# A change to a kernel

A Trainium2 kernel in raw Bass. Each change is traced through the code before it is run; then its result is given, and at the end why.

## The inputs

From the reference program:

~~~python
kernel_name = 'mk_metaformer_d4_conv_nchw512_r4_8f98a1'
~~~

The reference program's inputs, by name, type and shape:

~~~text
x: float32 [2, 128, 48, 48]
L0_conv_gn_w: float32 [128]
L0_conv_gn_b: float32 [128]
L0_conv_qkv_w: float32 [384, 128, 3, 3]
L0_conv_qkv_b: float32 [384]
L0_conv_scale: float32 [8]
L0_conv_out_w: float32 [128, 128, 3, 3]
L0_conv_out_b: float32 [128]
L0_ffn_gate_w: float32 [128, 8]
L0_ffn_w1: float32 [8, 128, 512]
L0_ffn_b1: float32 [8, 512]
L0_ffn_w2: float32 [8, 512, 128]
L0_ffn_b2: float32 [8, 128]
L0_ffn_ln_g: float32 [128]
L0_ffn_ln_b: float32 [128]
L1_conv_Wq: float32 [16, 128]
L1_conv_bq: float32 [16]
L1_conv_Wk: float32 [16, 128]
L1_conv_bk: float32 [16]
L1_conv_Wv: float32 [128, 128]
L1_conv_bv: float32 [128]
L1_ffn_Wr: float32 [128, 8]
L1_ffn_br: float32 [8]
L1_ffn_W1: float32 [8, 128, 512]
L1_ffn_b1: float32 [8, 512]
L1_ffn_W2: float32 [8, 512, 128]
L1_ffn_b2: float32 [8, 128]
L2_conv_conv_w: float32 [32, 128, 1, 1]
L2_conv_conv_b: float32 [32]
L2_conv_conv_k_w: float32 [1, 2, 1, 1]
L2_conv_conv_k_b: float32 [1]
L2_conv_conv_k2_w: float32 [1, 2, 1, 1]
L2_conv_conv_k2_b: float32 [1]
L2_conv_conv_kernel_w: float32 [25, 1, 1, 1]
L2_conv_conv_kernel_b: float32 [25]
L2_conv_conv_kernel2_w: float32 [9, 1, 1, 1]
L2_conv_conv_kernel2_b: float32 [9]
L2_conv_adap_bias: float32 [32]
L2_conv_atrous_bias: float32 [32]
L2_conv_fuse_w: float32 [128, 64, 1, 1]
L2_conv_fuse_b: float32 [128]
L2_ffn_weight: float32 [128, 128]
L2_ffn_bias: float32 [128]
L3_conv_dw_w: float32 [128, 1, 3, 3]
L3_conv_dw_b: float32 [128]
L3_conv_bn1_g: float32 [128]
L3_conv_bn1_b: float32 [128]
L3_conv_bn1_m: float32 [128]
L3_conv_bn1_v: float32 [128]
L3_conv_pw_w: float32 [128, 128, 1, 1]
L3_conv_pw_b: float32 [128]
L3_conv_bn2_g: float32 [128]
L3_conv_bn2_b: float32 [128]
L3_conv_bn2_m: float32 [128]
L3_conv_bn2_v: float32 [128]
L3_ffn_router_w: float32 [128, 8]
L3_ffn_w1: float32 [8, 128, 256]
L3_ffn_w2: float32 [8, 256, 128]
L3_ffn_w3: float32 [8, 128, 256]
~~~

## The kernel

This version passes the check below. Parts that the changes do not touch are left out, as marked.

~~~python
import concourse.bass as bass
from concourse import mybir
from concourse.alu_op_type import AluOpType as ALU
from contextlib import ExitStack, contextmanager
F32 = mybir.dt.float32
F32R = mybir.dt.float32r
BF16 = mybir.dt.bfloat16
I32 = mybir.dt.int32
ACT = mybir.ActivationFunctionType
AX = mybir.AxisListType
ds = bass.ds
B, C, H, W = 2, 128, 48, 48
ROWS = B * H
TR = 8
T = TR * W
NT = ROWS // TR
TB = H // TR
NTOK = ROWS * W
NC = NTOK // 128
CH = T // 128
PW = W + 2
PF = W + 4
PK = W + 6
NH, DH = 8, 16
E = 8
QB = 8
WIN = QB + 6
KH = WIN * WIN // 2
NBLK = H // QB
# ... lines 30 to 32 left out
ROW = C + 4
# ... lines 34 to 36 left out
class Chain:
    def __init__(self, engine, semaphore):
        self.engine, self.semaphore, self.count = engine, semaphore, 0
    def __call__(self, instruction):
        self.count += 1
        instruction.then_inc(self.semaphore, 1)
        self.engine.wait_ge(self.semaphore, self.count)
# ... lines 44 to 67 left out
class Stage:
    def __init__(self, nc, name):
        self.nc, self.name, self.sems, self.ctx = nc, name, [], ExitStack()
    def sb(self, name, shape, dt=F32):
        return self.ctx.enter_context(self.nc.sbuf_tensor(f"{self.name}_{name}", shape, dt))
    def ps(self, name, shape=(128, 512), dt=F32):
        return self.ctx.enter_context(self.nc.psum_tensor(f"{self.name}_{name}", list(shape), dt))
    def sem(self, name):
# ... lines 76 to 85 left out
def rows48(ap):
    return ap.rearrange("p (r w) -> p r w", w=W)
# ... lines 88 to 93 left out
def layer_norm(nc, P, name, X, eps, out, second=None, loads=(), gate=None):
    outputs = 2 if second else 1
    with Stage(nc, name) as s:
        rows = s.sb("rows", [128, NC, C])
# ... lines 98 to 100 left out
        scale = [s.sb(f"scale{m}", [128, NC]) for m in range(outputs)]
        shift = [s.sb(f"shift{m}", [128, NC]) for m in range(outputs)]
        normed = [[s.sb(f"normed{m}{u}", [128, CH, C]) for u in range(2)] for m in range(outputs)]
        turned = [s.ps(f"turned{u}") for u in range(2)]
        back = [[s.ps(f"back{m}{u}") for u in range(2)] for m in range(outputs)]
        rows_turned, copied, measured, step, root_in, root_out, scale_ready = map(
            s.sem, ("rows_turned", "copied", "measured", "step", "root_in", "root_out", "scale_ready"))
        normed_ready, turned_back, stored = ([s.sem(f"{n}{m}") for m in range(outputs)] for n in ("normed_ready", "turned_back", "stored"))
        with nc.Block() as block:
            @block.sync
            def _(sp):
                for target, source, arrived in loads:
                    sp.dma_start(target, source).then_inc(arrived, 16)
            @block.tensor
            def _(pe):
# ... lines 116 to 134 left out
                if gate:
                    pe.wait_ge(stored[outputs - 1], NT)
# ... lines 137 to 139 left out
            def _(act):
                act.preload_act_table(ACT.Sqrt)
                for t in range(NT):
                    act.wait_ge(rows_turned, t + 1)
                    act.activation(rows[:, t * CH:(t + 1) * CH, :].rearrange("p n c -> p (n c)"), turned[t % 2][:, 0:T], ACT.Copy).then_inc(copied, 1)
# ... lines 145 to 149 left out
                for t in range(NT):
                    if second:
                        if t >= 2:
                            act.wait_ge(turned_back[1], t - 1)
                        for j in range(CH):
                            n = t * CH + j
                            last = act.activation(normed[1][t % 2][:, j, :], rows[:, n, :], ACT.Identity, bias=shift[1][:, n:n + 1], scale=scale[1][:, n:n + 1])
                        last.then_inc(normed_ready[1], 1)
                    act.wait_ge(turned_back[0], t + 1)
                    act.activation(out[:, t * TR:(t + 1) * TR, :], rows48(back[0][t % 2][:, 0:T]), ACT.Copy).then_inc(stored[0], 1)
            @block.vector
            def _(dve):
                link = Chain(dve, step)
                for t in range(NT):
                    dve.wait_ge(copied, t + 1)
                    for n in range(t * CH, (t + 1) * CH):
                        last = dve.bn_stats(stats[:, n, :], rows[:, n, :])
# ... lines 167 to 169 left out
                link(dve.tensor_tensor(apart[:, :], stats[:, :, 1], stats[:, :, 4], ALU.subtract))
# ... lines 171 to 181 left out
                link(dve.tensor_copy(scale[0][:, :], rstd[0][:, :]))
                if second:
                    link(dve.tensor_tensor(scale[1][:, :], rstd[0][:, :], rstd[1][:, :], ALU.mult))
                for m in range(outputs):
                    link(dve.scalar_tensor_tensor(shift[m][:, :], total[:, :], -0.5, scale[m][:, :], ALU.mult, ALU.mult))
                dve.sem_inc(scale_ready, 1)
                for t in range(NT):
                    if t >= 2:
                        dve.wait_ge(turned_back[0], t - 1)
                    for j in range(CH):
                        n = t * CH + j
                        last = dve.tensor_scalar(normed[0][t % 2][:, j, :], rows[:, n, :], scale[0][:, n:n + 1], shift[0][:, n:n + 1], ALU.mult, ALU.add)
                    last.then_inc(normed_ready[0], 1)
                    if second:
# ... lines 196 to 202 stand in the diff
        square = s.sb("square", [128, B])
        group = s.sb("group", [128, B, 2])
# ... lines 205 to 216 stand in the diff
                for b in range(B):
                    for t in range(TB):
                        last = dve.bn_stats(stats[:, b, t, :], XN[:, b * H + t * TR:b * H + (t + 1) * TR, :].rearrange("p r w -> p (r w)"))
                link(last)
                for b in range(B):
                    last = dve.bn_aggr(moments[:, b, :], stats[:, b, :, :].rearrange("p t s -> p (t s)"))
                link(last)
                link(dve.tensor_tensor(square[:, :], moments[:, :, 0], moments[:, :, 0], ALU.mult))
                dve.tensor_tensor(moments[:, :, 1], moments[:, :, 1], square[:, :], ALU.add).then_inc(moments_ready, 1)
                dve.wait_ge(grouped_ready, 1)
                link(dve.tensor_copy(group[:, :, :].rearrange("p b s -> p (b s)"), grouped[:, 0:2 * B]))
                link(dve.tensor_tensor(square[:, :], group[:, :, 0], group[:, :, 0], ALU.mult))
                link(dve.tensor_tensor(var[:, :], group[:, :, 1], square[:, :], ALU.subtract))
                link(dve.tensor_scalar(shifted[:, :], var[:, :], 1e-5, None, ALU.add))
                dve.reciprocal(inv[:, :], shifted[:, :]).then_inc(inv_ready, 1)
                dve.wait_ge(rstd_ready, 1)
                link(dve.tensor_scalar(gain[:, :], rstd[:, :], P("gn_w"), None, ALU.mult))
# ... lines 234 to 241 stand in the diff
                pe.matmul(grouped[:, 0:2 * B], P("group_mean"), moments[:, :, :].rearrange("p b s -> p (b s)"),
# ... lines 243 to 255 stand in the diff
        inv = s.sb("inv", [128, 2, NC, NH])
        factor = s.sb("factor", [128, 2, NC, NH])
        spread = [s.sb(f"spread{m}", [128, CH, NH, DH]) for m in range(2)]
        conv = [s.ps(f"conv{c}") for c in range(3)]
        heads = [s.ps(f"heads{m}") for m in range(2)]
        bcast = [s.ps(f"bcast{m}") for m in range(2)]
        conv_ready, conv_used, evacuated, squared, squares_used, zeroed = map(
            s.sem, ("conv_ready", "conv_used", "evacuated", "squared", "squares_used", "zeroed"))
        step, inv_ready, factor_ready, spread_ready, turned, scaled = map(
            s.sem, ("step", "inv_ready", "factor_ready", "spread_ready", "turned", "scaled"))
        def in_key_image(image, b, i):
            return image[:, ds(b * PK + i * TR + 3, TR), 3:3 + W]
        with nc.Block() as block:
            @block.gpsimd
            def _(pool):
                pool.memset(KP[:, :, :], 0.0).then_inc(zeroed, 1)
# ... lines 272 to 294 stand in the diff
                        pe.wait_ge(scaled, t * 2 + m + 1)
                        for j in range(CH):
                            last = pe.transpose(bcast[m][:, j * 128:(j + 1) * 128],
                                                spread[m][:, j, :, :].rearrange("p h d -> p (h d)"), P("identity"))
                        last.then_inc(turned, 1)
            @block.scalar
            def _(act):
                act.preload_act_table(ACT.Sqrt)
                act.sem_inc(conv_used, 3)
                act.wait_ge(zeroed, 2)
                with act.Fori(0, B) as b, act.Fori(0, TB) as i:
                    t = b * TB + i
                    for c, target in enumerate((tile(Q, t), in_key_image(KP, b, i), in_key_image(VP, b, i))):
                        act.wait_ge(conv_ready, t * 3 + c + 1)
                        act.activation(target, rows48(conv[c][:, 0:T]), ACT.Identity, bias=P("qkv_b", first=c, width=1)).then_inc(conv_used, 1)
                act.wait_ge(inv_ready, 1)
# ... lines 311 to 313 left out
                act.sem_inc(turned, 2)
                with act.Fori(0, NT) as t:
                    for m in range(2):
                        act.wait_ge(turned, t * 2 + m + 1)
                        act.activation(spread[m][:, :, :, :].rearrange("p c h d -> p (c h) d"),
                                       along(factor[:, m, ds(t * CH, CH), :].rearrange("p n h -> p (n h)"), DH), ACT.Copy).then_inc(spread_ready, 1)
            @block.vector
            def _(dve):
                link = Chain(dve, step)
                with dve.Fori(0, B) as b, dve.Fori(0, TB) as i:
                    t = b * TB + i
                    dve.wait_ge(conv_used, t * 3 + 2 + 3)
                    dve.wait_ge(squares_used, t + 1)
                    dve.tensor_tensor(squares[0][:, :, :], tile(Q, t), tile(Q, t), ALU.mult)
                    dve.tensor_tensor(squares[1][:, :, :], in_key_image(KP, b, i), in_key_image(KP, b, i), ALU.mult).then_inc(squared, 1)
                dve.wait_ge(squares_used, NT + 1)
# ... lines 330 to 333 left out
                scale = P("scale").rearrange("p (a h) -> p a h", a=1).broadcast_to([128, 2 * NC, NH])
                flat = inv[:, :, :, :].rearrange("p m n h -> p (m n) h")
                dve.tensor_tensor(flat, flat, scale, ALU.mult).then_inc(inv_ready, 1)
                dve.sem_inc(scaled, 2)
                dve.wait_ge(zeroed, 2)
                with dve.Fori(0, B) as b, dve.Fori(0, TB) as i:
                    t = b * TB + i
                    dve.wait_ge(turned, t * 2 + 1 + 2)
                    dve.tensor_tensor(tile(Q, t), tile(Q, t), rows48(bcast[0][:, 0:T]), ALU.mult).then_inc(scaled, 1)
                    dve.wait_ge(turned, t * 2 + 2 + 2)
                    dve.tensor_tensor(in_key_image(KP, b, i), in_key_image(KP, b, i), rows48(bcast[1][:, 0:T]), ALU.mult).then_inc(scaled, 1)
def neighbourhood(nc, P, Q, KP, VP, mask_dram, query_dram, OP):
    BLOCKS = B * NBLK * NBLK
    PAIRS = NH // 2
    NQ = QB * QB
    with Stage(nc, "na") as s:
        mask_all = s.sb("mask_all", [1 + 2 * QB, NBLK * NBLK, 2 * KH], BF16)
        query_side = s.sb("query_side", [1 + 2 * QB, NH, NQ], BF16)
# ... lines 352 to 363 left out
        loaded, prepared, staged, queries_ready = map(s.sem, ("loaded", "prepared", "staged", "queries_ready"))
        scored, exped, v_turned, v_ready, mixed_ready, inv_ready, normed_ready, o_turned, o_stored = map(
            s.sem, ("scored", "exped", "v_turned", "v_ready", "mixed_ready", "inv_ready", "normed_ready", "o_turned", "o_stored"))
        def block_rows(engine, body, apart):
            for b in range(B):
                first, last = 0, NBLK
                if apart == b * NBLK:
                    body(b, 0)
                    first = 1
                if apart == b * NBLK + NBLK - 1:
                    last = NBLK - 1
                with engine.Fori(first, last) as by:
                    body(b, by)
                if last < NBLK:
                    body(b, last)
        with nc.Block() as block:
            @block.sync
            def _(sp):
                sp.dma_start(mask_all[:, :, :], mask_dram).then_inc(loaded, 16)
# ... lines 383 to 388 stand in the diff
                pool.wait_ge(loaded, 32)
                def stage(b, by):
                    for bx in range(NBLK):
                        n, u = (b * NBLK + by) * NBLK + bx, bx % 2
                        pool.wait_ge(scored, n + 1)
                        row = ds(b * PK + by * QB, WIN)
                        pool.tensor_copy(keys[u][:, :, :], KP[:, row, bx * QB:bx * QB + WIN])
                        pool.tensor_copy(mask[u][:, :], mask_all[:, ds(by * NBLK + bx, 1), :].rearrange("p a k -> p (a k)"))
                        pool.tensor_copy(values[u][:, :, :], VP[:, row, bx * QB:bx * QB + WIN]).then_inc(staged, 1)
                block_rows(pool, stage, None)
            @block.vector
            def _(dve):
                def mask_queries(b, by, bx):
                    n, u = (b * NBLK + by) * NBLK + bx, bx % 2
                    dve.wait_ge(scored, n + 1)
                    patch = Q[:, ds(b * H + by * QB, QB), bx * QB:(bx + 1) * QB]
# ... lines 405 to 413 left out
                def normalise(n, u):
# ... lines 415 to 417 left out
                    for s_ in range(2):
                        part = slice(s_ * NQ, (s_ + 1) * NQ)
                        last = dve.reciprocal(inv[u][part, :], mix[part, :, s_, DH])
                    last.then_inc(inv_ready, 1)
                    dve.wait_ge(inv_ready, n + 1)
                    for s_ in range(2):
                        part = slice(s_ * NQ, (s_ + 1) * NQ)
                        last = dve.tensor_tensor(normed[u][part, :, s_, :], mix[part, :, s_, 0:DH], along(inv[u][part, :], DH), ALU.mult)
                    last.then_inc(normed_ready, 1)
                dve.sem_inc(v_ready, 1)
# ... lines 428 to 434 stand in the diff
                        mask_queries(b, by, bx)
                        if not isinstance(n, int) or n >= 1:
                            place_values(n - 1, 1 - u)
                        if not isinstance(n, int) or n >= 2:
                            normalise(n - 2, u)
                block_rows(dve, body, 0)
                place_values(BLOCKS - 1, 1)
                normalise(BLOCKS - 2, 0)
                normalise(BLOCKS - 1, 1)
            @block.scalar
            def _(act):
# ... lines 446 to 450 left out
                act.sem_inc(exped, FREE)
                act.sem_inc(o_stored, 1)
                exponentiate(0, 0)
                exponentiate(1, 1)
                def body(b, by):
                    for bx in range(NBLK):
# ... lines 457 to 460 left out
                        act.activation(OP[:, ds(b * PW + by * QB + 1, QB), 1 + bx * QB:1 + (bx + 1) * QB],
                                       turned_o[:, 0:NQ].rearrange("c (y x) -> c y x", x=QB), ACT.Copy).then_inc(o_stored, 1)
                block_rows(act, body, B * NBLK - 1)
            @block.tensor
            def _(pe):
# ... lines 466 to 495 left out
                pe.sem_inc(scored, FREE)
                pe.sem_inc(mixed_ready, FREE)
                pe.sem_inc(o_turned, FREE)
                pe.wait_ge(loaded, 32)
                pe.wait_ge(prepared, 4)
# ... lines 501 to 513 left out
def out_conv(nc, P, OP, wout, XN, X):
    with Stage(nc, "oc") as s:
        conv = [s.ps(f"conv{u}") for u in range(2)]
        conv_ready, conv_used, summed = map(s.sem, ("conv_ready", "conv_used", "summed"))
        with nc.Block() as block:
            @block.gpsimd
            def _(pool):
                pool.tensor_tensor(X[:, :, :], X[:, :, :], XN[:, :, :], ALU.add).then_inc(summed, 1)
            @block.tensor
            def _(pe):
                with pe.Fori(0, B) as b, pe.Fori(0, TB // 2) as i:
                    for u in range(2):
                        t = b * TB + i * 2 + u
                        pe.wait_ge(conv_used, t + 1)
                        for tap in range(9):
                            last = pe.matmul(rows48(conv[u][:, 0:T]), wout[:, tap, :],
                                             OP[:, ds(b * PW + (i * 2 + u) * TR + tap // 3, TR), tap % 3:tap % 3 + W],
                                             start=tap == 0, stop=tap == 8)
                        last.then_inc(conv_ready, 1)
            @block.vector
            def _(dve):
                dve.sem_inc(conv_used, FREE)
                dve.wait_ge(summed, 1)
                with dve.Fori(0, NT // 2) as i:
                    for u in range(2):
                        t = i * 2 + u
                        dve.wait_ge(conv_ready, t + 1)
                        dve.scalar_tensor_tensor(tile(X, t), rows48(conv[u][:, 0:T]), P("out_b"), tile(X, t), ALU.add, ALU.add).then_inc(conv_used, 1)
def prefix(link, dve, a, b, out, length, at):
    source, target, step = a, b, 1
    while step < length:
# ... lines 545 to 547 left out
        source, target, step = to, source, step * 2
def dispatch(nc, P, name, XF, logits_ps, bias, top, renormalise, tokens, token_of, target_of, second_of, expert_codes):
# ... lines 550 to 552 left out
    with Stage(nc, name) as s:
        logits, shifted, expo, probs, left, near, counted, other, before, place = (
            s.sb(n, [128, NC, E]) for n in ("logits", "shifted", "expo", "probs", "left", "near", "counted", "other", "before", "place"))
# ... lines 556 to 568 left out
        rows = s.sb("rows", [128, NC, ROW])
        within, totals, found = s.ps("within"), s.ps("totals"), s.ps("found")
        turned = [s.ps(f"turned{u}") for u in range(2)]
        step, exp_in, exp_out, picked, ranked, rows_turned, rows_copied, gates_ready, written = map(
            s.sem, ("step", "exp_in", "exp_out", "picked", "ranked", "rows_turned", "rows_copied", "gates_ready", "written"))
        slots_ready, by_dve, by_pool, placed = map(s.sem, ("slots_ready", "by_dve", "by_pool", "placed"))
# ... lines 575 to 578 left out
        def flat(ap):
            return ap[:, :, :].rearrange("p n e -> p (n e)")
        def every_token(ap):
            return ap.rearrange("p (a e) -> p a e", a=1).broadcast_to([128, NC, E])
        with nc.Block() as block:
            @block.tensor
            def _(pe):
# ... lines 586 to 593 left out
                pe.matmul(totals[:, 0:NC * E], P("ones"), flat(counted), start=True, stop=True).then_inc(ranked, 1)
# ... lines 595 to 602 left out
            def _(act):
# ... lines 604 to 606 left out
                for t in range(NT):
                    act.wait_ge(rows_turned, t + 1)
                    act.activation(rows[:, t * CH:(t + 1) * CH, 0:C], turned[t % 2][:, 0:T].rearrange("p (n c) -> p n c", c=C), ACT.Copy).then_inc(rows_copied, 1)
            @block.sync
            def _(sp):
                sp.wait_ge(rows_copied, NT)
                sp.wait_ge(gates_ready, 1)
                sp.dma_start(tokens.rearrange("(n p) c -> p n c", p=128), rows[:, :, :]).then_inc(written, 16)
                sp.wait_ge(written, 16)
            def find(engine, i, ready):
                k, n = ITEMS[i]
                if i >= RING:
                    engine.wait_ge(placed, i - RING + 1)
# ... lines 620 to 628 left out
            def _(dve):
# ... lines 630 to 640 left out
                dve.tensor_tensor(shifted[:, :, :], logits[:, :, :], per_token(peak), ALU.subtract).then_inc(exp_in, 1)
# ... lines 642 to 655 left out
                if top == 1:
                    dve.tensor_copy(counted[:, :, :], pick[0][:, :, :]).then_inc(picked, 1)
                    dve.sem_inc(gates_ready, 1)
# ... lines 659 to 691 left out
                dve.sem_inc(slots_ready, 1)
# ... lines 693 to 715 left out
def experts(nc, P, name, tokens, token_of, target_of, second_of, expert_codes, w_in, act_func, biases, w_out, targets, weights_loaded, gated_unit, weighted):
    G = GROUP
# ... lines 718 to 720 left out
    HID = 256 if gated_unit else 512
    HC = HID // 128
    with Stage(nc, name) as s:
        rows = [s.sb(f"rows{u}", [128, G, ROW]) for u in range(2)]
# ... lines 725 to 736 left out
        rows_turned, source_ready, gates_ready, to_ready, xg_ready, pre_ready, biased, hidden, turned, ht_ready, out_ready, taken, y_ready, sending, sent = map(
            s.sem, ("rows_turned", "source_ready", "gates_ready", "to_ready", "xg_ready", "pre_ready", "biased", "hidden", "turned", "ht_ready",
                    "out_ready", "taken", "y_ready", "sending", "sent"))
        fetching, gate_step = s.sem("fetching"), s.sem("gate_step")
        apart = s.sb("apart", [128, G])
        rows_loaded = [s.sem(f"rows_loaded{u}") for u in range(2)]
        scattered = [[s.sem(f"scattered{u}{a}") for a in range(G)] for u in range(2)]
# ... lines 744 to 765 left out
        with nc.Block() as block:
            @block.tensor
            def _(pe):
# ... lines 769 to 776 left out
                def step(j, r):
# ... lines 778 to 807 left out
            def _(act):
# ... lines 809 to 811 left out
                def step(j, r):
# ... lines 813 to 834 left out
            def _(dve):
# ... lines 836 to 838 left out
                def take_gates(j, g):
                    u = g % 2
                    dve.wait_ge(rows_loaded[u], (j + g // 2) * LOADS + LOADS)
                    if weighted:
                        first, second = rows[u][:, :, C], rows[u][:, :, C + 1]
# ... lines 844 to 850 left out
                def step(j, r):
# ... lines 852 to 933 left out
def combine(nc, P, name, targets, top, X, extra=None):
    PARTS = 4
    with Stage(nc, name) as s:
        rows = [s.sb(f"rows{k}", [128, NC, C]) for k in range(top)]
# ... lines 938 to 941 left out
        with nc.Block() as block:
            @block.sync
            def _(sp):
                for g in range(PARTS):
                    for k in range(top):
                        first = k * NTOK + g * per * 128
# ... lines 948 to 977 left out
def attention(nc, P, XN, X):
# ... lines 979 to 989 left out
    with Stage(nc, "at") as s:
        q, k = (s.sb(n, [STK, NTOK], F32R) for n in ("q", "k"))
        high = [s.sb(f"high{m}", [128, T], F32R) for m in range(2)]
        v = s.sb("v", [128, NC, VC])
        with ExitStack() as first:
# ... lines 995 to 997 left out
            with nc.Block() as block:
# ... lines 999 to 1020 left out
                def _(dve):
                    dve.memset(v[:, :, C:VC], 1.0)
                    for t in range(NT):
                        for m, (out, bias, low) in enumerate(((q, "bq", LOW_Q), (k, "bk", LOW_K))):
                            rows = slice(low, low + DH)
# ... lines 1026 to 1042 left out
        q_staged, sampled_ready, sampled_used, peaks_ready, peaks_turned, peaks_staged, scored, exped, mixed_ready, normed_ready, mix_turned, added, step = map(
            s.sem, ("q_staged", "sampled_ready", "sampled_used", "peaks_ready", "peaks_turned", "peaks_staged", "scored", "exped",
                    "mixed_ready", "normed_ready", "mix_turned", "added", "step"))
        peak_step, inv_ready = s.sem("peak_step"), s.sem("inv_ready")
# ... lines 1047 to 1053 left out
        with nc.Block() as block:
# ... lines 1055 to 1126 left out
            def _(dve):
# ... lines 1128 to 1133 left out
                def stage_peaks(g, u):
# ... lines 1135 to 1141 left out
                    dve.tensor_tensor(peak_parts[:, :, 1], minus_peak[:, :], peak_high[:, :], ALU.subtract).then_inc(peaks_ready, 1)
                    dve.wait_ge(peaks_turned, g + 1 + 1)
                    dve.tensor_copy(staged[u][0:32, :], turned[0:32, 0:T]).then_inc(peaks_staged, 1)
                def normalise(g):
# ... lines 1146 to 1149 left out
                    last.then_inc(inv_ready, 1)
                    dve.wait_ge(inv_ready, g + 1)
# ... lines 1152 to 1154 left out
                def add(g):
                    dve.wait_ge(mix_turned, g + 1 + 1)
                    dve.scalar_tensor_tensor(tile(X, g), rows48(turned[:, 0:T]), P("bv"), tile(X, g), ALU.add, ALU.add).then_inc(added, 1)
# ... lines 1158 to 1168 left out
                dve.sem_inc(sampled_used, FREE)
                dve.sem_inc(peaks_turned, 1)
                dve.sem_inc(mix_turned, 1)
                dve.sem_inc(normed_ready, 1)
                dve.sem_inc(added, 2)
# ... lines 1174 to 1180 left out
def dynamic_conv(nc, P, XN, X):
    TAPS = 10
    CM = 32
    with Stage(nc, "dc") as s:
# ... lines 1185 to 1187 left out
        bias = s.sb("bias", [128, 1])
# ... lines 1189 to 1193 left out
        conv = [s.ps(f"conv{u}") for u in range(2)]
        zeroed, step, mean_ready, g_pre, g_ready, bias_pre, pre_ready, act_taken, dve_taken, filters_ready, f_ready, conv_ready, conv_used = map(
            s.sem, ("zeroed", "step", "mean_ready", "g_pre", "g_ready", "bias_pre", "pre_ready", "act_taken", "dve_taken",
                    "filters_ready", "f_ready", "conv_ready", "conv_used"))
        def copy_of_f(t, j):
            b, i = t // TB, t % TB
            row = b * PF + i * TR + 2
            first = 1 if j == 3 else 0
            return F[j * CM:(j + 1) * CM, row:row + TR, first + 2 - j:2 - j + W], first
        with nc.Block() as block:
            @block.gpsimd
            def _(pool):
                pool.memset(F[:, :, :], 0.0).then_inc(zeroed, 1)
            @block.tensor
            def _(pe):
                for t in range(NT):
# ... lines 1210 to 1212 left out
                    pe.matmul(rows48(pre[t % 2][:, 0:T]), P("conv_w"), XN[:, t * TR:(t + 1) * TR, :], start=True, stop=True).then_inc(pre_ready, 1)
                pe.matmul(bias_ps[:, 0:1], P("fuse1", rows=CM), P("adap_b", rows=CM), start=True, stop=False)
                pe.matmul(bias_ps[:, 0:1], P("fuse2", rows=CM), P("atrous_b", rows=CM), start=False, stop=True).then_inc(bias_pre, 1)
# ... lines 1216 to 1218 left out
                pe.wait_ge(act_taken, NT)
                pe.wait_ge(dve_taken, NT)
# ... lines 1221 to 1231 left out
            def _(act):
                act.preload_act_table(ACT.Relu)
                act.wait_ge(zeroed, 1)
                for t in range(NT):
                    act.wait_ge(pre_ready, t + 1)
                    for j in range(2):
                        target, first = copy_of_f(t, j)
                        last = act.activation(target, rows48(pre[t % 2][j * CM:(j + 1) * CM, 0:T])[:, :, first:W], ACT.Relu,
                                              bias=P("conv_b")[j * CM:(j + 1) * CM, :])
                    last.then_inc(act_taken, 1)
                act.wait_ge(g_pre, 1)
                act.activation(g[:, :], g_ps[:, 0:B], ACT.Relu, bias=P("conv_b")).then_inc(g_ready, 1)
            @block.vector
            def _(dve):
# ... lines 1246 to 1249 left out
                dve.tensor_scalar(mean[:, :], sums[:, :], 1.0 / (H * W), None, ALU.mult).then_inc(mean_ready, 1)
                dve.wait_ge(zeroed, 1)
                for t in range(NT):
                    dve.wait_ge(pre_ready, t + 1)
                    for j in range(2, 4):
                        target, first = copy_of_f(t, j)
# ... lines 1256 to 1275 left out
                dve.sem_inc(filters_ready, 1)
                dve.sem_inc(conv_used, FREE)
                with dve.Fori(0, NT // 2) as i:
                    for u in range(2):
                        t = i * 2 + u
                        dve.wait_ge(conv_ready, t + 1)
                        dve.scalar_tensor_tensor(tile(X, t), rows48(conv[u][:, 0:T]), bias[:, 0:1], tile(X, t), ALU.add, ALU.add).then_inc(conv_used, 1)
def quantised(nc, P, U, X):
    with Stage(nc, "qf") as s:
# ... lines 1285 to 1290 left out
        step, sums_ready, totals_ready, shifted_ready, sign_ready, weight_ready, product_ready, y_ready, y_used, rounding = map(
            s.sem, ("step", "sums_ready", "totals_ready", "shifted_ready", "sign_ready", "weight_ready", "product_ready", "y_ready", "y_used", "rounding"))
        with nc.Block() as block:
            @block.tensor
            def _(pe):
# ... lines 1296 to 1298 left out
                with pe.Fori(0, NT // 2) as i:
                    for u in range(2):
                        t = i * 2 + u
                        pe.wait_ge(y_ready, t + 1)
                        pe.matmul(rows48(product[u][:, 0:T]), weight[:, :], tile(U, t), start=True, stop=True).then_inc(product_ready, 1)
            @block.scalar
            def _(act):
                act.preload_act_table(ACT.Sign)
                act.sem_inc(y_ready, FREE)
                act.wait_ge(shifted_ready, 1)
                act.activation(sign[:, :], shifted[:, :], ACT.Sign).then_inc(sign_ready, 1)
                with act.Fori(0, NT // 2) as i:
                    for u in range(2):
# ... lines 1312 to 1314 left out
                        act.activation(y[u][:, :, :], rows48(product[u][:, 0:T]), ACT.Identity, bias=P("b2f")).then_inc(y_ready, 1)
            @block.vector
            def _(dve):
# ... lines 1318 to 1322 left out
                dve.tensor_scalar(shifted[:, :], P("w2f"), totals[:, 0:1], None, ALU.subtract).then_inc(shifted_ready, 1)
# ... lines 1324 to 1327 left out
                dve.sem_inc(y_used, FREE)
                dve.sem_inc(rounding, 1)
# ... lines 1330 to 1351 left out
def pruned(nc, P, XN, X):
    with Stage(nc, "pr") as s:
# ... lines 1354 to 1358 left out
        shifted, inv, root, gain, shift = (s.sb(n, [128, 2]) for n in ("shifted", "inv", "root", "gain", "shift"))
        peak, keep = (s.sb(n, [128, 2, B]) for n in ("peak", "keep"))
        conv = [s.ps(f"conv{u}") for u in range(2)]
        zeroed, step, padded, inv_ready, root_ready, affine, diagonal_ready, conv_ready, conv_used, acc_ready, h1_ready = map(
            s.sem, ("zeroed", "step", "padded", "inv_ready", "root_ready", "affine", "diagonal_ready", "conv_ready", "conv_used", "acc_ready", "h1_ready"))
        weight_ready, mixed_ready, h2_ready = map(s.sem, ("weight_ready", "mixed_ready", "h2_ready"))
        image = lambda tensor, b: tensor[:, b * H:(b + 1) * H, :]
        with nc.Block() as block:
            @block.gpsimd
            def _(pool):
                pool.memset(XP[:, :, :], 0.0).then_inc(zeroed, 1)
            @block.tensor
            def _(pe):
                pe.wait_ge(diagonal_ready, 1)
                pe.wait_ge(padded, 2)
# ... lines 1374 to 1380 left out
                for b in range(B):
                    pe.wait_ge(weight_ready, b + 1)
                    with pe.Fori(0, TB // 2) as i:
                        for u in range(2):
                            pe.wait_ge(conv_used, i * 2 + (TB * (b + 1) + u + 1))
                            pe.matmul(rows48(conv[u][:, 0:T]), weight[:, b, :], tile(H1, i * 2 + (b * TB + u)), start=True, stop=True).then_inc(mixed_ready, 1)
            @block.scalar
            def _(act):
                act.preload_act_table(ACT.Sqrt)
                act.sem_inc(conv_used, FREE)
                act.wait_ge(zeroed, 1)
                for b in range(B):
                    act.activation(XP[:, b * PW + 1:b * PW + 1 + H, 1:1 + W], image(XN, b), ACT.Copy).then_inc(padded, 1)
                act.wait_ge(inv_ready, 1)
                act.activation(root[:, :], inv[:, :], ACT.Sqrt).then_inc(root_ready, 1)
                act.wait_ge(affine, 1)
                with act.Fori(0, TB // 2) as i:
                    for u in range(2):
                        act.wait_ge(conv_ready, i * 2 + (u + 1))
                        act.activation(tile(H1, i * 2 + (TB + u)), rows48(conv[u][:, 0:T]), ACT.Relu, bias=shift[:, 0:1], scale=gain[:, 0:1]).then_inc(conv_used, 1)
                act.wait_ge(acc_ready, 1)
                act.activation(image(H1, 0), acc[:, :, :], ACT.Relu, bias=shift[:, 0:1], scale=gain[:, 0:1]).then_inc(h1_ready, 1)
                with act.Fori(0, NT // 2) as i:
                    for u in range(2):
                        act.wait_ge(mixed_ready, i * 2 + (u + 1))
                        act.activation(tile(H1, i * 2 + u), rows48(conv[u][:, 0:T]), ACT.Relu, bias=shift[:, 1:2], scale=gain[:, 1:2]).then_inc(conv_used, 1)
            @block.vector
            def _(dve):
# ... lines 1409 to 1412 left out
                dve.reciprocal(inv[:, :], shifted[:, :]).then_inc(inv_ready, 1)
                for tap in range(9):
                    last = dve.tensor_scalar(diagonal[:, tap, :], P("identity"), P("dw_w", first=tap, width=1), None, ALU.mult)
                last.then_inc(diagonal_ready, 1)
                dve.wait_ge(root_ready, 1)
                for m, bias in enumerate(("dw_b", "pw_b")):
                    link(dve.tensor_scalar(gain[:, m:m + 1], root[:, m:m + 1], P(f"bn{m + 1}_g"), None, ALU.mult))
                    link(dve.tensor_scalar(shift[:, m:m + 1], P(bias), P(f"bn{m + 1}_m"), None, ALU.subtract))
                    link(dve.tensor_scalar(shift[:, m:m + 1], shift[:, m:m + 1], gain[:, m:m + 1], P(f"bn{m + 1}_b"), ALU.mult, ALU.add))
                dve.sem_inc(affine, 1)
                dve.wait_ge(padded, 1)
                link(dve.tensor_scalar(acc[:, :, :], XP[:, 0:H, 0:W], P("dw_w", width=1), None, ALU.mult))
                for tap in range(1, 9):
                    done = dve.scalar_tensor_tensor(acc[:, :, :], XP[:, tap // 3:tap // 3 + H, tap % 3:tap % 3 + W], P("dw_w", first=tap, width=1),
                                                    acc[:, :, :], ALU.mult, ALU.add)
                    if tap < 8:
                        link(done)
                done.then_inc(acc_ready, 1)
                for b in range(B):
                    if b == 0:
                        dve.wait_ge(h1_ready, 1)
                    else:
                        dve.wait_ge(conv_used, TB + FREE)
                    link(dve.tensor_reduce(peak[:, 0, b:b + 1], image(H1, b).rearrange("p r w -> p (r w)"), AX.X, ALU.max))
                    link(dve.tensor_scalar(keep[:, 0, b:b + 1], peak[:, 0, b:b + 1], 4.0, None, ALU.is_ge))
                    dve.tensor_scalar(weight[:, b, :], P("pw"), keep[:, 0, b:b + 1], None, ALU.mult).then_inc(weight_ready, 1)
                for b in range(B):
                    dve.wait_ge(conv_used, TB * (b + 2) + FREE)
                    link(dve.tensor_reduce(peak[:, 1, b:b + 1], image(H1, b).rearrange("p r w -> p (r w)"), AX.X, ALU.max))
                    link(dve.tensor_scalar(keep[:, 1, b:b + 1], peak[:, 1, b:b + 1], 0.001, None, ALU.is_ge))
                    dve.scalar_tensor_tensor(image(X, b), image(H1, b), keep[:, 1, b:b + 1], image(X, b), ALU.mult, ALU.add)
def build(nc, x, params, masks, query_side, wqkv_in, wout_in, w1_0, w2_0, bias_0, w1_1, w2_1, bias_1, w13_3, w2_3, out,
          first=0, last=8):
    HID = E * 4 * 128
    HID3 = E * 2 * 128
    tokens = nc.dram_tensor("tokens", (NTOK, ROW), F32, kind="Internal").ap()
    targets = nc.dram_tensor("targets", (2 * NTOK + 2 * GROUP * 128, C), F32, kind="Internal").ap()
    with ExitStack() as ctx:
        sb = lambda name, shape, dt=F32: ctx.enter_context(nc.sbuf_tensor(name, shape, dt))
# ... lines 1452 to 1458 stand in the diff
            at, w = PARAMS[name]
# ... lines 1460 to 1490 stand in the diff
            with ExitStack() as tables:
                token_of, target_of, second_of = (tables.enter_context(nc.sbuf_tensor(f"{name}_{n}", [128, TILES[top]], F32))
                                                  for n in ("token_of", "target_of", "second_of"))
                expert_codes = tables.enter_context(nc.sbuf_tensor(f"{name}_expert_codes", [1, TILES[top] // GROUP], I32))
                dispatch(nc, P, f"{name}d", XF, logits, bias, top, renormalise, tokens, token_of, target_of, second_of, expert_codes)
                experts(nc, P, f"{name}e", tokens, token_of, target_of, second_of, expert_codes, store[0], act_func, biases, store[1],
                        targets, weights_loaded, gated_unit, weighted=top == 2)
            combine(nc, P, f"{name}c", targets, top, X, extra)
        def layer3_weights():
            return [(store_a[:, 0:2 * HID3], w13_3, loaded_3), (store_a[:, 2 * HID3:3 * HID3], w2_3, loaded_3)]
        def layer1_weights():
            return [(store_b[:, 0:HID], w1_1, loaded_1), (store_b[:, HID:2 * HID], w2_1, loaded_1)]
        if first <= 1 < last:
            with nc.sbuf_tensor("V", [128, ROWS, W], F32) as V, nc.psum_tensor("logits_1", [128, 512], F32) as logits:
                into, out_of = halves(store_a, HID)
                layer_norm(nc, P, "ln1", X, 1e-5, U, second=(V, 1e-5),
                           loads=[(into, w1_0, loaded_0), (out_of, w2_0, loaded_0), (biases[:, :], bias_0, loaded_0)] + layer1_weights(),
                           gate=(P("gate_0"), logits))
                mixture("m1", V, logits, None, 2, False, (into, out_of), ACT.Gelu, (loaded_0, 48), extra=U)
        if first <= 2 < last:
            layer_norm(nc, P, "ln2", X, 1e-6, U)
            attention(nc, P, U, X)
        if first <= 3 < last:
            with nc.psum_tensor("logits_3", [128, 512], F32) as logits:
                layer_norm(nc, P, "ln3", X, 1e-5, U, loads=[(biases[:, :], bias_1, loaded_1)]
                           + layer3_weights() + (layer1_weights() if first > 1 else []), gate=(P("gate_1"), logits))
                mixture("m3", U, logits, P("br"), 1, False, halves(store_b, HID), ACT.Gelu, (loaded_1, 48))
        if first <= 4 < last:
            layer_norm(nc, P, "ln4", X, 1e-6, U)
            dynamic_conv(nc, P, U, X)
        if first <= 5 < last:
            layer_norm(nc, P, "ln5", X, 1e-5, U)
            quantised(nc, P, U, X)
        if first <= 6 < last:
            layer_norm(nc, P, "ln6", X, 1e-6, U)
            pruned(nc, P, U, X)
        if first <= 7 < last:
            with nc.psum_tensor("logits_7", [128, 512], F32) as logits:
                layer_norm(nc, P, "ln7", X, 1e-5, U, loads=layer3_weights() if first > 3 else [], gate=(P("gate_3"), logits))
                mixture("m7", U, logits, None, 2, True, (store_a[:, 0:2 * HID3], store_a[:, 2 * HID3:3 * HID3]), ACT.Silu,
                        (loaded_3, 32), gated_unit=True)
        with Stage(nc, "store") as s:
            stored = s.sem("stored")
            with nc.Block() as block:
                @block.sync
                def _(sp):
                    sp.dma_start(out.rearrange("b c h w -> c b (h w)"), images(X)).then_inc(stored, 16)
                    sp.wait_ge(stored, 16)
def _pack(given):
# ... lines 1540 to 1546 left out
    for row in (0, 2, 4):
        tap3[0, :, row] = tap3[2, :, row] = tap3[0, :, 5 + row] = 1
    def column(a):
# ... lines 1550 to 1554 left out
        for row in at:
# ... lines 1556 to 1627 left out
def _inputs(given):
    import numpy as np
    g = {name: np.asarray(a) for name, a in given.items()}
    def conv(a):
# ... lines 1632 to 1636 left out
    masks, query_side = _window_masks()
    def bias(b1, b2):
# ... lines 1639 to 1657 left out
~~~

## The check

Each version is built for the chip and then run in the instruction-level simulator with its race detector on. The run must end, and the outputs must be finite and agree with the reference within bounds. A version can fail by a data race, a semaphore race, a deadlock, NaN or inf, wrong values, a read of memory that it has not written, or a refusal by the build. The simulator fills memory that was never written with NaN and refuses most reads of bytes that still belong to an earlier tile. The race detector takes semaphore waits and drains, with what follows from them, as order. Queue order serves between TensorE's matmuls and transposes, except in the row-tile case below; on another engine it does not order a compute instruction's write after an earlier compute instruction's read, whatever the distance. It also counts as data races, when nothing orders them, two engines on one PSUM bank and 32-partition quadrant, reads included; two matmuls from different row tiles of one tiling mode into one bank and quadrant; and two Pool instructions in which different Q7 cores both read or both write the same 16 partitions, the cores being counted from each operand's start partition. A wait on an engine's compute instruction covers its earlier compute instructions. Most reads of SBUF or PSUM bytes last written under another tensor's name are refused, padding included.

## Change 1, to the kernel above

~~~diff
--- before.py
+++ after.py
@@ -196,7 +196,14 @@
                         dve.wait_ge(turned_back[1], t + 1)
                         dve.tensor_scalar(second[0][:, t * TR:(t + 1) * TR, :], rows48(back[1][t % 2][:, 0:T]), P("ln_g"), P("ln_b"),
                                           ALU.mult, ALU.add).then_inc(stored[1], 1)
-def group_norm(nc, P, XN, HP):
+def clear_padding(engine, image):
+    for row, rows in ((0, 1), (PW - 1, 2), (2 * PW - 1, 1)):
+        engine.memset(image[:, row:row + rows, :].bitcast(F32), 0.0)
+    for b in range(B):
+        for column in (0, PW - 1):
+            last = engine.memset(image[:, b * PW + 1:(b + 1) * PW - 1, column:column + 1].bitcast(F32), 0.0)
+    return last
+def group_norm(nc, P, XN, high, low, full, weights, weights_high, weights_low, weights_loaded):
     with Stage(nc, "gn") as s:
         stats = s.sb("stats", [128, B, TB, 6])
         moments = s.sb("moments", [128, B, 2])
@@ -205,12 +212,17 @@
         var, shifted, inv, rstd, gain, shift, drop = (
             s.sb(n, [128, B]) for n in ("var", "shifted", "inv", "rstd", "gain", "shift", "drop"))
         grouped = s.ps("grouped")
-        step, moments_ready, grouped_ready, inv_ready, rstd_ready, affine_ready, zeroed = map(
-            s.sem, ("step", "moments_ready", "grouped_ready", "inv_ready", "rstd_ready", "affine_ready", "zeroed"))
+        step, moments_ready, grouped_ready, inv_ready, rstd_ready, affine_ready, weights_split, second_ready = map(
+            s.sem, ("step", "moments_ready", "grouped_ready", "inv_ready", "rstd_ready", "affine_ready", "weights_split", "second_ready"))
+        def inside(image, b):
+            return image[:, b * PW + 1:b * PW + 1 + H, 1:1 + W]
         with nc.Block() as block:
             @block.gpsimd
             def _(pool):
-                pool.memset(HP[:, :, :], 0.0).then_inc(zeroed, 1)
+                clear_padding(pool, high)
+                clear_padding(pool, low)
+                pool.wait_ge(weights_split, 1)
+                pool.tensor_tensor(weights_low, weights, weights_high, ALU.subtract)
             @block.vector
             def _(dve):
                 link = Chain(dve, step)
@@ -234,8 +246,11 @@
                 link(dve.tensor_tensor(drop[:, :], group[:, :, 0], gain[:, :], ALU.mult))
                 dve.tensor_scalar(shift[:, :], drop[:, :], -1.0, P("gn_b"), ALU.mult, ALU.add).then_inc(affine_ready, 1)
                 dve.wait_ge(affine_ready, 1)
-                dve.wait_ge(zeroed, 1)
-                dve.tensor_scalar(HP[:, 1:1 + H, 1:1 + W], XN[:, 0:H, :], gain[:, 0:1], shift[:, 0:1], ALU.mult, ALU.add)
+                dve.tensor_scalar(full[:, 0:H, :], XN[:, 0:H, :], gain[:, 0:1], shift[:, 0:1], ALU.mult, ALU.add)
+                link(dve.tensor_scalar(inside(high, 0), XN[:, 0:H, :], gain[:, 0:1], shift[:, 0:1], ALU.mult, ALU.add))
+                dve.tensor_tensor(inside(low, 0), full[:, 0:H, :], inside(high, 0), ALU.subtract)
+                dve.wait_ge(second_ready, 1)
+                dve.tensor_tensor(inside(low, 1), full[:, H:2 * H, :], inside(high, 1), ALU.subtract)
             @block.tensor
             def _(pe):
                 pe.wait_ge(moments_ready, 1)
@@ -243,13 +258,14 @@
                           start=True, stop=True).then_inc(grouped_ready, 1)
             @block.scalar
             def _(act):
+                act.wait_ge(weights_loaded, 32)
+                act.activation(weights_high, weights, ACT.Copy).then_inc(weights_split, 1)
                 act.wait_ge(inv_ready, 1)
                 act.activation(rstd[:, :], inv[:, :], ACT.Sqrt).then_inc(rstd_ready, 1)
                 act.wait_ge(affine_ready, 1)
-                act.wait_ge(zeroed, 1)
-                act.activation(HP[:, PW + 1:PW + 1 + H, 1:1 + W], XN[:, H:2 * H, :], ACT.Identity,
-                               bias=shift[:, 1:2], scale=gain[:, 1:2])
-def qkv(nc, P, HP, wqkv, weights_loaded, Q, KP, VP):
+                act.activation(full[:, H:2 * H, :], XN[:, H:2 * H, :], ACT.Identity, bias=shift[:, 1:2], scale=gain[:, 1:2])
+                act.activation(inside(high, 1), XN[:, H:2 * H, :], ACT.Identity, bias=shift[:, 1:2], scale=gain[:, 1:2]).then_inc(second_ready, 1)
+def qkv(nc, P, high, low, weights_high, weights_low, Q, KP, VP):
     with Stage(nc, "qkv") as s:
         squares = [s.sb(f"squares{m}", [128, TR, W]) for m in range(2)]
         length = s.sb("length", [128, 2, NC, NH])
@@ -272,23 +288,30 @@
                 pool.memset(VP[:, :, :], 0.0).then_inc(zeroed, 1)
             @block.tensor
             def _(pe):
-                pe.wait_ge(weights_loaded, 32)
-                pe.sem_inc(squares_used, 1)
-                with pe.Fori(0, B) as b, pe.Fori(0, TB) as i:
+                def convolve(b, i):
                     t = b * TB + i
                     for c in range(3):
                         pe.wait_ge(conv_used, t * 3 + c + 1)
-                        for tap in range(9):
-                            last = pe.matmul(rows48(conv[c][:, 0:T]), wqkv[:, tap, c * C:(c + 1) * C],
-                                             HP[:, ds(b * PW + i * TR + tap // 3, TR), tap % 3:tap % 3 + W],
-                                             start=tap == 0, stop=tap == 8)
+                        products = [(tap, w, x) for tap in range(9) for w, x in ((weights_high, high), (weights_high, low), (weights_low, high))]
+                        for k, (tap, w, x) in enumerate(products):
+                            last = pe.matmul(rows48(conv[c][:, 0:T]), w[:, tap, c * C:(c + 1) * C],
+                                             x[:, ds(b * PW + i * TR + tap // 3, TR), tap % 3:tap % 3 + W],
+                                             start=k == 0, stop=k == len(products) - 1)
                         last.then_inc(conv_ready, 1)
+                def sum_heads(t):
                     pe.wait_ge(squared, t + 1)
                     for m in range(2):
                         for j in range(CH):
                             last = pe.matmul(heads[m][:, ds((t * CH + j) * NH, NH)], chunk(squares[m], j), P("head_of"),
                                              start=True, stop=True)
                     last.then_inc(squares_used, 1)
+                pe.sem_inc(squares_used, 1)
+                convolve(0, 0)
+                for b in range(B):
+                    with pe.Fori(1 - b, TB) as i:
+                        sum_heads(i + (b * TB - 1))
+                        convolve(b, i)
+                sum_heads(NT - 1)
                 with pe.Fori(0, NT) as t:
                     for m in range(2):
                         pe.wait_ge(spread_ready, t * 2 + m + 1)
@@ -383,6 +406,7 @@
                 sp.dma_start(query_side[:, :, :], query_dram).then_inc(loaded, 16)
             @block.gpsimd
             def _(pool):
+                clear_padding(pool, OP).then_inc(prepared, 1)
                 for u in range(2):
                     pool.memset(columns[u][:, :, :, :], 1.0).then_inc(prepared, 1)
                     pool.memset(normed[u][:, :, :, :], 0.0).then_inc(prepared, 1)
@@ -428,7 +452,7 @@
                 dve.wait_ge(loaded, 32)
                 dve.tensor_scalar(query_side[0:1, :, :], P("scale", rows=1).rearrange("p (h a) -> p h a", a=1)
                                   .broadcast_to([1, NH, NQ]), -1.0, None, ALU.mult).then_inc(queries_ready, 1)
-                dve.wait_ge(prepared, 4)
+                dve.wait_ge(prepared, 5)
                 def body(b, by):
                     for bx in range(NBLK):
                         n, u = (b * NBLK + by) * NBLK + bx, bx % 2
@@ -1452,7 +1476,6 @@
         X = sb("X", [128, ROWS, W])
         U = sb("U", [128, ROWS, W])
         params_sb = sb("params_sb", [128, PARAMS.width])
-        store_a = sb("store_a", [128, 2 * HID])
         loaded, conv_loaded, loaded_0, loaded_1, loaded_3 = map(
             nc.alloc_semaphore, ("loaded", "conv_loaded", "loaded_0", "loaded_1", "loaded_3"))
         def P(name, rows=128, first=0, width=None):
@@ -1460,31 +1483,33 @@
             return params_sb[0:rows, at + first:at + first + (width or w - first)]
         def images(tensor):
             return tensor[:, :, :].rearrange("p (b r) w -> p b (r w)", b=B)
-        wqkv = store_a[:, 0:27 * C]
-        wout = store_a[:, 27 * C:36 * C]
         with nc.Block() as block:
             @block.sync
             def _(sp):
                 sp.dma_start(images(X), x.rearrange("b c h w -> c b (h w)")).then_inc(loaded, 16)
                 sp.dma_start(params_sb[:, :], params).then_inc(loaded, 16)
-                if first == 0:
-                    sp.dma_start(wqkv, wqkv_in).then_inc(conv_loaded, 16)
-                    sp.dma_start(wout, wout_in).then_inc(conv_loaded, 16)
                 sp.wait_ge(loaded, 32)
         def halves(store, width):
             return store[:, 0:width], store[:, width:2 * width]
         if first <= 0 < last:
             with ExitStack() as layer:
                 lsb = lambda name, shape: layer.enter_context(nc.sbuf_tensor(name, shape, F32))
-                padded = lsb("padded", [128, B * PW, PW])
                 Q = lsb("Q", [128, ROWS, W])
                 KP = lsb("KP", [128, B * PK, PK])
                 VP = lsb("VP", [128, B * PK, PK])
-                layer_norm(nc, P, "ln0", X, 1e-6, U)
-                group_norm(nc, P, U, padded)
-                qkv(nc, P, padded, wqkv.rearrange("p (t c) -> p t c", t=9), conv_loaded, Q, KP, VP)
-                neighbourhood(nc, P, Q, KP, VP, masks, query_side, padded)
-                out_conv(nc, P, padded, wout.rearrange("p (t c) -> p t c", t=9), U, X)
+                wout = lsb("wout", [128, 9, C])
+                flat = lambda w: w[:, :, :].rearrange("p a b -> p (a b)")
+                wqkv = flat(KP)[:, 0:27 * C]
+                layer_norm(nc, P, "ln0", X, 1e-6, U, loads=[(wqkv, wqkv_in, conv_loaded), (flat(wout), wout_in, conv_loaded)])
+                with ExitStack() as split:
+                    high, low, wqkv_high, wqkv_low = (split.enter_context(nc.sbuf_tensor(name, shape, F32R)) for name, shape in (
+                        ("high", [128, B * PW, PW]), ("low", [128, B * PW, PW]), ("wqkv_high", [128, 9, 3 * C]), ("wqkv_low", [128, 9, 3 * C])))
+                    group_norm(nc, P, U, high, low, Q, wqkv, flat(wqkv_high), flat(wqkv_low), conv_loaded)
+                    qkv(nc, P, high, low, wqkv_high, wqkv_low, Q, KP, VP)
+                attended = lsb("attended", [128, B * PW, PW])
+                neighbourhood(nc, P, Q, KP, VP, masks, query_side, attended)
+                out_conv(nc, P, attended, wout, U, X)
+        store_a = sb("store_a", [128, 2 * HID])
         store_b = sb("store_b", [128, 2 * HID])
         biases = sb("biases", [128, E * (512 + C)])
         def mixture(name, XF, logits, bias, top, renormalise, store, act_func, weights_loaded, extra=None, gated_unit=False):
~~~

### Trace

1. Hunks in order.
 - A new `clear_padding` memsets the borders of a padded image. `group_norm` now takes `high, low, full, weights...`.
 - Its semaphores swap `zeroed` for `weights_split, second_ready`. Pool clears padding and writes `weights_low`.
 - DVE writes `full`, `high`, `low`.
 - ACT writes `weights_high` and the second image.
 - `qkv` PE code becomes `convolve`/`sum_heads` with 27 products and a skewed loop.
 - `neighbourhood` clears `OP` padding. The DVE wait on `prepared` goes from 4 to 5.
 - `build` moves `store_a` after layer 0, loads `wqkv` into `KP` bytes and `wout` into its own tensor, and adds four F32R tensors and `attended`.

2. Does `clear_padding` cover exactly the border? PW=50. The rows are 0; 49 and 50; 99. The columns 0 and 49 cover rows 1..48 and 51..98. The interior writes of `inside(image, b)` are rows 1..48 and 51..98, columns 1..48. Border and interior are disjoint and together fill 100x50. So dropping `dve.wait_ge(zeroed, 1)` leaves no byte written by both Pool and DVE or ACT. The pieces are also mutually disjoint among the Pool memsets.

3. Weights path. `layer_norm` on SP issues two DMAs, each adding 16 to `conv_loaded`. ACT does `act.wait_ge(weights_loaded, 32)`, the full total, so neither DMA can be partly landed. The Trainium skill states that only the full 16 per DMA means the data has landed. ACT then writes `weights_high` and increments `weights_split`. Pool waits 1 and reads `weights` and `weights_high`, so both are ordered. `wqkv` has 3456 floats, and `KP` has 108*54 = 5832 floats, so the view fits and carries the name KP.

4. Is `KP` overwritten too soon? `pool.memset(KP...)` is in the qkv block, after the group_norm block has ended. The last Pool `tensor_tensor` in group_norm has no increment. The old code likewise left its final `HP` writes without one and read them on PE in the next block, so the passing version already depended on the block end for that order. The removed `pe.wait_ge(weights_loaded, 32)` is replaced by the ACT wait. It covers `wout` as well, since 32 counts both loads.

5. DVE order in group_norm. It writes `full[:, 0:H]`, then `link(...)` on `inside(high, 0)`. The link's wait covers that instruction and the earlier `full` write. Then `low` for image 0 reads both. For image 1, ACT writes `full[:, H:2H]`, then `high` with `second_ready`; DVE waits 1, which covers both ACT writes. ACT's reads of `shift` and `gain` follow `affine_ready`, as before. `full` is `Q`, [128,96,48], written and read under one name, and overwritten by ACT only in the qkv block.

6. Operand legality. Vector and Pool read F32 and F32R and write F32R, all in SBUF from partition 0. F32R tensors and a high/low subtraction also exist in the attention layer. The memset goes through `.bitcast(F32)`. Whether the builder rejects an F32 zero under an F32R matmul operand is not shown by any printed line, and the Trainium skill does not say. Rounding leaves zero unchanged.

7. qkv PE loop, TB=6, NT=12. `convolve(0, 0)` waits `conv_used` 1, 2, 3, met by `act.sem_inc(conv_used, 3)`.
 - For b=0, i=1..5: `sum_heads(i - 1)` handles 0..4 and `convolve` handles t=1..5.
 - For b=1, i=0..5: `sum_heads(i + 5)` handles 5..10 and `convolve` handles 6..11.
 - The tail is `sum_heads(11)`. Each tile occurs once.

8. Can it hang? At t=1, c=0, the wait is 4: the initial 3 plus ACT's first evacuation of tile 0. `sum_heads(0)` waits `squared` 1. DVE gives that after `conv_used` reaches 5 (Q and K stored) and `squares_used` reaches 1, from PE's initial increment. A middle trip, t=6: `sum_heads(5)` needs `squared` 6; DVE needs `conv_used` 20 and `squares_used` 6. The latter is the initial 1 plus sums 0..4. Last: 12 sums plus 1 give 13, meeting `dve.wait_ge(squares_used, NT + 1)`. No cycle appears.

9. PSUM. Three `conv`, two `heads` and two `bcast` banks make 7. Each conv group of 27 starts at k=0 and stops at k=26 without interruption in its bank; `heads` matmuls go to other banks. The image slice reaches row 50+40+2+8 = 100, in bounds. The inner run is 48 and the output 384 columns, under 512.

10. `prepared`. The increments, all Pool, are clear, columns0, normed0, columns1, normed1, now five. PE still has `pe.wait_ge(prepared, 4)`. Could PE touch `normed[1]` before its memset? `normed[u]` is completed by DVE, signalled through `normed_ready`, and DVE waits 5 first. The fourth increment covers both `columns`, and `place_values` also comes after DVE's wait. PE's exact reads are left out. On the printed chain, the short wait is backed by DVE's. One engine supplies the increments in order, so which increment satisfies 4 is fixed.

11. `attended` takes space freed by `split`. Padding comes from Pool and interior from ACT rows `b * PW + by * QB + 1`, columns from 1; the two are disjoint, and together they write every byte `out_conv` reads.

12. Space in qkv, bytes per partition: X and U 36864; Q 18432, KP and VP 46656, wout 4608; split 20000*2 + 13824*2 = 67648. That totals 174208. Stage tensors are near 15000. About 23 KB of roughly 208 KiB stays for `params_sb`, whose width is not printed, so the total cannot be formed. A dozen or so 128-wide matrices would be about 6 to 7 KB. `store_a` now follows layer 0 and is absent from this peak.

13. Numerically, high*high + high*low + low*high drops only low*low, which lies near fp32 rounding; no systematic change follows.

14. Weighing: no certain fault was found. The riskiest new access is the unsynchronised padding clear beside interior writes, closed by the disjoint ranges of `inside` and `clear_padding`. Next is PE's stale wait of 4, closed by `dve.wait_ge(prepared, 5)` ahead of `normed_ready`. The remaining risks are a builder check on F32R and the unseen space total. The forecast is a pass.

Verdict before the run: it passes the check (chance of passing: 73 in 100).

### Result

The version passed the check.

## Why change 1 passed

A near version was refused by the build:

~~~text
AssertionError: memset: ap has dtype dt.float32r, which MEMSET cannot write (the compiler back end fails NEFF generation with NCC_IXCG864, an ISA check); memset a float32 bitcast of the access pattern instead, ap.bitcast(dt.float32), which fills it with the constant's float32 bits (a float32r matmul truncates the low 12 mantissa bits of whatever the tile holds)
  line 1508, in build: group_norm(nc, P, U, high, low, Q, wqkv, wqkv_high, conv_loaded)
  line 218, in group_norm: @block.gpsimd
  line 220, in _: clear_padding(pool, high)
  line 201, in clear_padding: engine.memset(image[:, row:row + rows, :], 0.0)
~~~

From that version to this one (the hunks that bear on the fault; 5 others are left out):

~~~diff
--- before.py
+++ after.py
@@ -199,8 +199,10 @@
 def clear_padding(engine, image):
     for row, rows in ((0, 1), (PW - 1, 2), (2 * PW - 1, 1)):
-        engine.memset(image[:, row:row + rows, :], 0.0)
-    engine.memset(image[:, :, 0:1], 0.0)
-    return engine.memset(image[:, :, PW - 1:PW], 0.0)
-def group_norm(nc, P, XN, high, low, full, weights, weights_high, weights_loaded):
+        engine.memset(image[:, row:row + rows, :].bitcast(F32), 0.0)
+    for b in range(B):
+        for column in (0, PW - 1):
+            last = engine.memset(image[:, b * PW + 1:(b + 1) * PW - 1, column:column + 1].bitcast(F32), 0.0)
+    return last
+def group_norm(nc, P, XN, high, low, full, weights, weights_high, weights_low, weights_loaded):
     with Stage(nc, "gn") as s:
         stats = s.sb("stats", [128, B, TB, 6])
~~~

The easiest place to break is the padding of `high` and `low`. Both are allocated as `F32R`, and Pool must write their borders with `memset`. In `clear_padding` every call writes through `.bitcast(F32)`, so the instruction sees float32 and the zeros land in the same bytes.

The near version called `engine.memset(image[:, row:row + rows, :], 0.0)` on `high`. The build refused it: "ap has dtype dt.float32r, which MEMSET cannot write". The message gives the remedy this version uses, a float32 bitcast of the access pattern. The deciding rule comes from the message. It also says that a float32r matmul truncates the low 12 mantissa bits of what the tile holds, which leaves zero as zero. The same bitcast is harmless on `OP`, which is already F32.

The other risk is the removed `zeroed` wait. Rows 0, 49, 50 and 99, with columns 0 and 49 of rows 1 to 48 and 51 to 98, leave exactly the range of `inside(image, b)`. The Pool clears therefore never share a byte with the DVE and ACT writes. The near version cleared the columns over all rows, but those also miss the interior, so its message says nothing on that point. Its other differences, such as a `group_norm` without `weights_low`, were not run.

On a chip. No chip run of this version is shown, and a pass in the simulator leaves that open.

The trace in hindsight. The forecast was right. Step 2 decided it for ordering: border and interior are disjoint. Step 6 noticed the bitcast but left the dtype rule open; the result settles that the builder accepts the bitcast, and the near message shows why it is needed. Step 12 is false in "Stage tensors are near 15000": the printed `qkv` tensors come to 3072 + 2304 + 2304 + 2304 + 3072 = 13056 bytes, for 187264 with its 174208, and the pass settles the space doubt. Step 4 rests on the old block end as precedent, and step 10 partly on left-out lines. The pass supports both in the simulator only.

To carry over. When a tile becomes float32r for a matmul, check each `memset` on it for a float32 bitcast. When a whole-tile clear and its wait are replaced by a border clear, check that border and interior are disjoint and together cover the tile.
